# A change to a kernel

A Trainium2 kernel in raw Bass. Each change is traced through the code before it is run; then its result is given, and at the end why.

## The inputs

From the reference program:

~~~python
kernel_name = 'mk_seq_postln_d1_jaxref_r4_b59cee'
_drawn_inputs = setup_inputs
def setup_inputs(seed: int=0):
    np.random.seed(seed)
    _w = jnp.asarray
    def _L0_attn_setup():
        import jax, jax.numpy as jnp
        import numpy as np
        IN_FEATURES = 512
        HEAD_NUM = 64
        D = IN_FEATURES // HEAD_NUM
        SCALE = float(np.sqrt(D))
        key = jax.random.key(seed)
        ks = jax.random.split(key, 9)
        F = IN_FEATURES
        x = jax.random.normal(ks[0], (4, 256, F), dtype=jnp.float32)
        w = lambda k: jax.random.normal(k, (F, F), dtype=jnp.float32) * 0.02
        b = lambda k: jax.random.normal(k, (F,), dtype=jnp.float32) * 0.01
        return {'x': x, 'Wq': w(ks[1]), 'bq': b(ks[2]), 'Wk': w(ks[3]), 'bk': b(ks[4]), 'Wv': w(ks[5]), 'bv': b(ks[6]), 'Wo': w(ks[7]), 'bo': b(ks[8])}
    _L0_attn_in = _L0_attn_setup()
    def _L0_ffn_setup():
        import jax, jax.numpy as jnp
        import numpy as np
        TOPK = 6
        CAP = 256
        ROUTE_SCALE = 1.0
        key = jax.random.key(seed)
        k = jax.random.split(key, 6)
        B, T, C = (2, 512, 512)
        E, H, HS = (64, 64, 128)
        std = 0.01
        return {'x': jax.random.normal(k[0], (B, T, C), jnp.float32), 'w_gate': jax.random.normal(k[1], (C, E), jnp.float32) * std, 'w_shared_up': jax.random.normal(k[2], (C, 2 * HS), jnp.float32) * std, 'w_shared_down': jax.random.normal(k[3], (HS, C), jnp.float32) * std, 'w_up': jax.random.normal(k[4], (E, C, 2 * H), jnp.float32) * std, 'w_down': jax.random.normal(k[5], (E, H, C), jnp.float32) * std}
    _L0_ffn_in = _L0_ffn_setup()
    _d = {'L0_attn_x': _L0_attn_in['x'], 'L0_attn_Wq': _L0_attn_in['Wq'], 'L0_attn_bq': _L0_attn_in['bq'], 'L0_attn_Wk': _L0_attn_in['Wk'], 'L0_attn_bk': _L0_attn_in['bk'], 'L0_attn_Wv': _L0_attn_in['Wv'], 'L0_attn_bv': _L0_attn_in['bv'], 'L0_attn_Wo': _L0_attn_in['Wo'], 'L0_attn_bo': _L0_attn_in['bo'], 'L0_ffn_w_gate': _L0_ffn_in['w_gate'], 'L0_ffn_w_shared_up': _L0_ffn_in['w_shared_up'], 'L0_ffn_w_shared_down': _L0_ffn_in['w_shared_down'], 'L0_ffn_w_up': _L0_ffn_in['w_up'], 'L0_ffn_w_down': _L0_ffn_in['w_down']}
    _x0 = _d['L0_attn_x']
    _d['L0_attn_x'] = jax.random.normal(jax.random.fold_in(jax.random.key(seed), 1), (1, 2048, 512), dtype=_x0.dtype)
    del _x0
    return _d
def setup_inputs(seed=0):
    import zlib
    import numpy as np
    out = dict(_drawn_inputs(seed))
    spreads = {}
    factors = {'L0_attn_Wq': 8.0,
     'L0_attn_bq': 8.0,
     'L0_attn_Wk': 8.0,
     'L0_attn_bk': 8.0,
     'L0_attn_Wv': 7.693,
     'L0_attn_bv': 8.0,
     'L0_attn_Wo': 6.288,
     'L0_attn_bo': 5.907,
     'L0_ffn_w_gate': 8.0,
     'L0_ffn_w_shared_up': 8.0,
     'L0_ffn_w_shared_down': 8.0,
     'L0_ffn_w_up': 8.0,
     'L0_ffn_w_down': 8.0}
    for name, (base, spread) in spreads.items():
        noise = np.random.default_rng([zlib.crc32(name.encode()), seed]).standard_normal(out[name].shape)
        drawn = base * np.exp(spread * noise) if base else spread * noise
        out[name] = jnp.asarray(drawn.astype(out[name].dtype))
    for name, factor in factors.items():
        out[name] = (out[name] * factor).astype(out[name].dtype)
    return out
~~~

## The kernel

This version passes the check below. Parts that the changes do not touch are left out, as marked.

~~~python
from contextlib import ExitStack
import numpy as np
import concourse.bass as bass
from concourse import mybir
F32 = mybir.dt.float32
F32R = mybir.dt.float32r
BF16 = mybir.dt.bfloat16
U32 = mybir.dt.uint32
ALU = mybir.AluOpType
ACT = mybir.ActivationFunctionType
AX = mybir.AxisListType
P = 128
BANK = 512
# ... lines 14 to 24 left out
def build(nc, x, x_t, Wq, bq, Wk, bk, Wv, bv, Wo, bo, w_gate, w_sup, w_sdown, w_up, w_down, out):
    _, T, C = x.shape
    D = 64
    H = C // D
    SCALE = float(np.sqrt(8.0))
    E = w_gate.shape[2]
# ... lines 31 to 35 left out
    QC = 256
    QT = QC // P
# ... lines 38 to 45 left out
    with ctx:
        def sb(name, shape, dt=F32, stack=ctx):
            return stack.enter_context(nc.sbuf_tensor(name, shape, dt))
        def sem(name):
            return ctx.enter_context(nc.semaphore(name))
# ... lines 51 to 57 left out
        inv_hbm = hbm("inv_hbm", (2, P, QT))
        slots = [ctx.enter_context(nc.psum_tensor(f"slot{i}", [P, 2 * BANK], F32)) for i in range(3)]
        pv_acc = ctx.enter_context(nc.psum_tensor("pv_acc", [P, BANK], F32))
        misc = ctx.enter_context(nc.psum_tensor("misc", [P, BANK], F32))
        ident = sb("ident", [P, P])
# ... lines 63 to 77 left out
        w_raw[0] = sb("w_raw0", [P, KC, C + D], F32, raw_k)
# ... lines 79 to 91 left out
        before = sb("before", [P, P], BF16, att)
# ... lines 93 to 95 left out
        row_min = sb("row_min", [P, 2, QT, 2], F32, att)
        row_sum = sb("row_sum", [P, 2, QT, 2], F32, att)
        row_inv = sb("row_inv", [P, QT], F32, att)
# ... lines 99 to 101 left out
        w_hi[0], w_lo[0] = (sb(name, [P, KC, C + D], F32R, pro) for name in ("w_hi0", "w_lo0"))
# ... lines 103 to 106 left out
        prob = sb("prob", [P, 2, QT, T], F32, att)
# ... lines 108 to 113 left out
        resid = [sb(f"resid{i}", [P, WITH], F32, att) for i in range(QT)]
# ... lines 115 to 137 left out
        resid += [sb(f"resid{i}", [P, WITH], F32, att) for i in range(QT, 2 * QT)]
        att.close()
        NB, NY, NU, DEFER = 8, 4, 4, 3
        late = ExitStack()
        rows_all = sb("rows_all", [P, NB, 2, WITH])
        rows = [rows_all[:, i, :, :] for i in range(NB)]
        sup_w = sb("sup_w", [P, KC, 2 * HS])
        sdown_w = sb("sdown_w", [HS, C])
        sup_hi = sb("sup_hi", [P, KC, 2 * HS], F32R)
        sup_lo = sb("sup_lo", [P, KC, 2 * HS], F32R)
        behind = ExitStack()
        rows_behind = [sb(f"rows_behind_{part}", [P, KC, CAP], F32R, behind) for part in ("hi", "lo")]
        behind.close()
        up_pairs = [sb(f"up_pair{i}", [P, 2, KC, 2 * HE]) for i in range(NB // 2 - 1)]
        routings[1].over_turned(sb("x1_t_late", [P, KC, P], F32, late))
        late.close()
        up_pairs.append(sb(f"up_pair{NB // 2 - 1}", [P, 2, KC, 2 * HE]))
        rows_hi = [sb(f"rows_hi{i}", [P, KC, CAP], F32R) for i in range(2)]
        rows_lo = [sb(f"rows_lo{i}", [P, KC, CAP], F32R) for i in range(2)]
        gate_e = [sb(f"gate_e{i}", [P, CAP]) for i in range(2)]
        gate_g = [sb(f"gate_g{i}", [P, CAP]) for i in range(2)]
        hid = [sb(f"hid{i}", [P, CAP]) for i in range(2)]
        base = sb("base", [P, NT, C])
        moe = ExitStack()
        down_w = [sb(f"down_w{i}", [2 * HE, C], F32, moe) for i in range(NB // 2)]
        y_out = [sb(f"y_out{i}", [P, 2, C], F32, moe) for i in range(NY)]
        up_hi = [sb(f"up_hi{i}", [P, KC, 2 * HE], F32R, moe) for i in range(NU)]
        up_lo = [sb(f"up_lo{i}", [P, KC, 2 * HE], F32R, moe) for i in range(NU)]
        row_at = sb("row_at", [P, 2 * E], U32, moe)
        hit = [sb(f"hit{i}", [P, 2, 2, TOPK], U32, moe) for i in range(2)]
        NP, ND = 13 + DEFER, 6
        rows_hi.append(sb("rows_hi2", [P, KC, CAP], F32R, moe))
        rows_lo.append(sb("rows_lo2", [P, KC, CAP], F32R, moe))
        up_pairs += [sb(f"up_pair{i}", [P, 2, KC, 2 * HE], F32, moe) for i in range(NB // 2, 11)]
        down_w += [sb(f"down_w{i}", [2 * HE, C], F32, moe) for i in range(NB // 2, ND)]
        up_pairs += [sb(f"up_pair{i}", [P, 2, KC, 2 * HE], F32, moe) for i in range(11, 13)]
        moe.close()
        rows_hi.append(rows_behind[0])
        rows_lo.append(rows_behind[1])
        LATE_ROWS = (0, 1, 3)
        NG, BY_PE = 7, 3
        got = [sb(f"got{i}", [P, TOPK, C]) for i in range(NG)]
        f_stats = hid[0][:, 0:12].rearrange("p (t n) -> p t n", t=2)
        f_mv = hid[0][:, 12:12 + 2 * NT].rearrange("p (t n) -> p t n", n=2)
        f_rstd, f_shift = (hid[0][:, 44 + i * NT:44 + (i + 1) * NT] for i in range(2))
        g_const, g_join, g_bias, g_root, g_count = (sem(f"pool_{n}") for n in (
# ... lines 184 to 190 stand in the diff
        a_exp, a_pt, a_acc = (sem(f"act_{n}") for n in ("exp", "p_turned", "acc"))
        a_x1t, a_score = sem("act_x1_turned"), sem("act_score")
        a_suphi, a_rhi, a_uphi, a_gate, a_y = (sem(f"act_{n}") for n in ("sup_hi", "rows_hi", "up_hi", "gate", "y"))
        v_xlo, v_wlo, v_klo, v_qlo, v_vadd = (sem(f"dve_{n}") for n in ("x_lo", "w_lo", "k_lo", "q_lo", "v_add"))
        v_min, v_pt, v_sum, v_inv = (sem(f"dve_{n}") for n in ("min", "p_turned", "sum", "inverse"))
        v_resid, v_norm = sem("dve_resid"), sem("dve_norm")
        v_meas, v_route = [sem(f"dve_measure{j}") for j in range(2)], [sem(f"dve_route{j}") for j in range(2)]
        v_suplo, v_rlo, v_gate, v_hid, v_base = (sem(f"dve_{n}") for n in (
            "sup_lo", "rows_lo", "gate", "hid", "base"))
        v_acc, v_fin, a_out = sem("dve_acc"), sem("dve_final"), sem("act_out")
        a_diag, p_comb, v_rowat, v_code = sem("act_diag"), sem("pe_combined"), sem("dve_row_at"), sem("dve_code")
        d_x = [sem(f"dma_x{i}") for i in range(KC + 3)]
        d_w = [sem(f"dma_w{i}") for i in range(KC + 2)]
        d_bias, d_bv, d_once, d_wo, d_zero, d_sup = (sem(f"dma_{n}") for n in (
            "bias", "bv", "once", "wo", "zero", "sup"))
        d_qst, d_q = [sem(f"dma_q_store{i}") for i in range(2)], [sem(f"dma_q{i}") for i in range(2)]
        d_moved, d_feats, d_st, d_st_late = (sem(f"dma_{n}") for n in ("moved", "feats", "x1_store", "x1_store_late"))
        d_wo_last, p_part, v_part = sem("dma_wo_last_head"), sem("pe_proj_part"), sem("dve_resid_part")
        d_inv, d_spread, g_scaled = sem("dma_inverse_store"), sem("dma_inverse_spread"), sem("pool_scaled")
        d_scat = [sem(f"dma_scatter{j}") for j in range(2)]
        d_resid = [sem(f"dma_resid{j}") for j in range(QT)]
        SH = NT // 2 - DEFER
        NI = SH + E
        for d in range(DEFER):
            unused = base[:, 2 * (SH - 1 + d):2 * (SH + d), :].rearrange("p t n -> p (t n)")
            up_pairs.append(unused.rearrange("p (g k h) -> p g k h", g=2, k=KC))
        d_r, d_up = [sem(f"dma_rows{b}") for b in range(NB)], [sem(f"dma_up{b}") for b in range(NP)]
        d_down = [sem(f"dma_down{b}") for b in range(ND)]
        d_yzero, d_fill = sem("dma_y_zero"), sem("dma_zero_block")
        d_y = [sem(f"dma_y{b}") for b in range(NY)]
        d_got = [sem(f"dma_got{i}") for i in range(NG)]
        d_last = [sem(f"dma_got_last{i}") for i in range(3)]
        d_o, v_last = sem("dma_out"), sem("dve_last")
        STEPS, LAG = 4, 6
        LAST = NCH * H * STEPS
        NS = NT // 2
        V_LATE = 2
        def outputs_at(n):
            if n >= NI - 1:
                return range(n - 1, n)
            if n >= NI - 6:
                return range(n - 1, n + 1) if (n - SH) % 2 else range(n - 2, n) if n == NI - 6 else range(0)
            return range(n - 2, n) if n >= SH + 2 and (n - SH) % 2 == 0 else range(0)
        LEAD = 3
        def flips_at(n):
            if SH - 3 <= n < SH:
# ... lines 237 to 240 left out
        for s in range(0, LAST + LAG, 2):
            takes += [("turn", s - LAG), ("turn", s - LAG + 1)] if s >= LAG else []
            takes += [("scores", s), ("scores", s + 1)] if s < LAST else []
# ... lines 244 to 253 left out
        def slot_of_take(*take):
            return slots[place_of[take] % 3]
        def wait_bank(e, take, bank):
            if place_of[take] < 3:
                return
            kind, n = takes[place_of[take] - 3]
            if kind == "k":
                e.wait_ge(v_klo, 2 * n + 2)
            elif kind == "q":
                e.wait_ge(v_qlo, n + 1)
            elif kind == "v":
                e.wait_ge(v_vadd, n + 1)
            elif kind == "scores":
                e.wait_ge(v_min, n + 1)
            elif kind == "turn":
                e.wait_ge((a_pt, v_pt)[bank], n + 1)
            elif kind == "flip":
                e.wait_ge(v_rlo, n + 1)
            elif kind == "part":
                e.wait_ge(v_part, 2)
            elif kind == "up":
                e.wait_ge(v_hid, n + 1)
            elif n < SH or n >= NI:
                e.wait_ge(v_base, n + 1 if n < SH else n - E + 1)
            else:
                y_made(e, n - SH)
# ... lines 280 to 288 left out
        def hid_free(e, n):
            if n >= NI:
                e.wait_ge(p_down, max(NI, n - 1))
            elif n >= SH:
                pair = (n - SH) // 2
                e.wait_ge(p_down, SH - 1 + SH % 2 if pair == 0 else SH + 2 * (pair - 1))
            elif n >= 2:
# ... lines 296 to 301 left out
        def x_piece(i):
            return (0, slice(i, i + 1)) if i < KC else (i - KC + 1, slice(0, KC))
        def w_piece(i):
            return (0, slice(i, i + 1)) if i < KC else (i - KC + 1, slice(0, KC))
# ... lines 306 to 316 left out
        wo_last = resid[QT][:, 0:C]
# ... lines 318 to 328 left out
        def attention_over(e):
            e.wait_ge(p_scores, LAST)
            e.wait_ge(p_pv, NCH * H)
# ... lines 332 to 338 left out
        def width_of(m):
            return C + D if m == 0 else C
        def keys_of(h, half, bank):
            p, odd = divmod(h, 2)
            place = 2 * p if bank == 0 else 2 * p + 1 if odd else 2 * ((p - 1) % (H // 2)) + 1
            rows_at = slice(D, P) if odd != bank else slice(0, D)
            return rows_at, [k_rows[rows_at, place, part, half, :] for part in range(2)]
        def keys_under_rows(n):
            return min((2 * (n + 1) * WITH - 1) // T + 1, H - 1)
        def head_used(e, h):
            e.wait_ge(p_scores, (END * H + h) * STEPS + STEPS)
        def sent_of_chunk(c, j):
            return rows[NS - 1][:, j, :] if c == END else resid[c % 2 * QT + j][:, :]
# ... lines 352 to 370 left out
        def rows_free(e, b, g):
# ... lines 372 to 374 left out
            elif b < SH - 1 or b == NS - 1:
# ... lines 376 to 379 left out
        def load_rows(e, n):
# ... lines 381 to 386 left out
            elif n >= SH:
# ... lines 388 to 398 left out
        def load_up(e, pair):
# ... lines 400 to 404 left out
            elif pair >= NB // 2:
# ... lines 406 to 417 left out
            elif pair == NB // 2 - 1:
# ... lines 419 to 431 left out
        LAST_TILE, BESIDE, PIECES = NT - 1, NT - 4, 3
# ... lines 433 to 449 left out
        def sync(e):
# ... lines 451 to 485 left out
            def load_q(m):
                c, h = divmod(m, H)
                if m >= 2:
                    e.wait_ge(p_scores, 4 * (m - 2) + 4)
                src = q_hbm[h // 2, :, (h % 2) * D:(h % 2 + 1) * D, c * QC:(c + 1) * QC].rearrange("s c q -> c s q")
                for half in (slice(0, D), slice(D, P)):
                    e.dma_start(q_stack[m % 2][half, :, :].bitcast(F32), src).then_inc(d_q[m % 2], 16)
# ... lines 493 to 498 left out
            def store_x1(t, j):
                e.wait_ge(v_norm, t + 1)
                e.dma_start(x1_hbm[t * P:(t + 1) * P, :], resid[t % (2 * QT)][:, 0:C]).then_inc(
# ... lines 502 to 509 left out
            def load_resid(c, j):
                if c == END:
                    head_used(e, keys_under_rows(NS - 1))
                elif c >= 2:
                    e.wait_ge(d_scat[j], 16 * TOPK * (c - 1))
                    e.wait_ge(d_st, 16 * 2 * (c - 1))
                e.dma_start(rows_of_chunk(c, j), x_tiles[c * QT + j]).then_inc(d_resid[j], 16)
            def load_for_shared(s):
# ... lines 518 to 520 left out
                elif s == 27:
                    for j in range(QT):
                        load_resid(END, j)
                elif s == 25:
# ... lines 525 to 527 left out
                elif s == 29:
                    e.wait_ge(d_scat[0], 16 * TOPK * (END - 1))
                    e.wait_ge(d_st, 16 * (NT - 4))
                    for half in (slice(0, D), slice(D, P)):
                        e.dma_start(wo_last[half, :], Wo[D:P, KC - 1, :]).then_inc(d_wo_last, 16)
                elif s in (33, 35, 37):
# ... lines 534 to 539 left out
            def spread_inverse(m):
# ... lines 541 to 543 left out
                e.dma_start(inv_all[m % 2][0:D, :],
                            inv_hbm[m % 2].rearrange("p j -> (p j)").partition_broadcast(D)).then_inc(d_spread, 16)
            jobs = []
            for s in range(LAST + LAG + 4):
                mj, uj = divmod(s - LAG - 2, STEPS)
                if mj >= 0 and uj == STEPS - 1 and mj < LAST_HEAD:
# ... lines 550 to 552 left out
                    e.dma_start(moved[mj % 2][0:D, :], acc[D:P, :]).then_inc(d_moved, 16)
                mf, uf = divmod(s - LAG - 4, STEPS)
                if mf >= 0 and uf == STEPS - 1 and mf % 2 and mf < LAST_HEAD:
                    e.wait_ge(g_scaled, mf + 1)
                    e.dma_start(feats_of(mf // H)[D:P, (mf % H) // 2, :], moved[1][0:D, :]).then_inc(d_feats, 16)
# ... lines 558 to 560 left out
                elif 0 <= m < LAST_HEAD and u == 3:
# ... lines 562 to 576 left out
                elif s >= 2 * STEPS and s % STEPS == 1:
# ... lines 578 to 609 left out
            for u in range(NT):
# ... lines 611 to 614 left out
                else:
                    for i in range(PIECES):
                        two = slice(2 * i, 2 * i + 2)
# ... lines 618 to 621 left out
        def gpsimd(e):
            e.memset(ident[:, :], 0.0).then_inc(g_const, 1)
            e.wait_ge(g_const, 1)
            e.affine_select(out=ident[:, :], in_=ident[:, :], compare_op=ALU.not_equal, fill=1.0, base=0,
# ... lines 626 to 699 left out
            for s in range(LAST + LAG + 4):
# ... lines 701 to 711 left out
                if mj >= 0 and uj == STEPS - 1 and mj < LAST_HEAD:
                    joined = moved[mj % 2][0:D, :]
                    e.wait_ge(a_acc, mj + 1)
                    e.wait_ge(d_moved, 16 * (mj + 1))
                    e.tensor_tensor(joined, acc[0:D, :], joined, ALU.add).then_inc(g_join, 1)
# ... lines 717 to 721 left out
                    e.tensor_tensor(
                        (joined if mj % 2 else feats_of(c)[0:D, k, :]).rearrange("d (j p) -> d j p", j=QT),
                        joined.rearrange("d (j p) -> d j p", j=QT),
                        inv_all[mj % 2][0:D, :].rearrange("d (p j) -> d j p", j=QT), ALU.mult).then_inc(g_scaled, 1)
# ... lines 726 to 753 left out
            for n, part in enumerate(FINAL):
                tiles = slice(part.start, part.stop)
# ... lines 756 to 764 left out
        def scalar(e):
            def split_weights(i):
# ... lines 767 to 770 left out
                cols = slice(0, width_of(m))
# ... lines 772 to 782 left out
            for n in range(8):
# ... lines 784 to 787 left out
                for bank in range(2):
                    e.activation(k_rows[:, 2 * pair + bank, 0, g, :],
                                 slot_of_take("k", n)[:, bank * BANK:(bank + 1) * BANK], ACT.Identity,
                                 bias=bias_k[:, bank, pair:pair + 1]).then_inc(a_khi, 1)
# ... lines 792 to 796 left out
            for n in range(8):
# ... lines 798 to 801 left out
                e.activation(q_hi[g][:, :], slot_of_take("q", n)[:, :], ACT.Identity,
                             bias=bias_q[:, pair:pair + 1]).then_inc(a_qhi, 1)
            constants_in(e)
            def flip_x1(c, j):
                e.wait_ge(p_x1t, 2 * c + j + 1)
                if j and c < END:
                    e.wait_ge(v_route[0], K_ROUTE * c + 9)
                elif c and not j:
                    e.wait_ge(v_route[1], K_ROUTE * (c - 1) + 9)
                e.activation(routing_of(c, j).x1_t[:, :, :], bank_of(c, j)[:, :].rearrange("p (k q) -> p k q", k=KC),
                             ACT.Copy).then_inc(a_x1t, 1)
            def raise_score(c, j):
                e.wait_ge(p_gate, 2 * c + j + 1)
                e.activation(routing_of(c, j).score[:, :], bank_of(c, j)[:, 0:E], ACT.Exp,
                             scale=-1.0).then_inc(a_score, 1)
            def chunk_end(c):
                to = ticks()
                yield from to(P0 + 2)
                flip_x1(c, 0)
                yield from to(P0 + 4)
                raise_score(c, 0)
                yield from to(P1 + 2)
                flip_x1(c, 1)
                yield from to(P1 + 4)
                raise_score(c, 1)
                yield from to(P1 + 30)
            def last_end(c):
                to = ticks()
                flip_x1(c, 0)
                yield from to(after(-2, 1))
                raise_score(c, 0)
                yield from to(after(-1, 1))
                flip_x1(c, 1)
                yield from to(after(0, 1))
                raise_score(c, 1)
            jobs = []
            for s in range(LAST + LAG + 4):
                r = s - LAG
                m, u = divmod(r, STEPS)
                mj, uj = divmod(r - 2, STEPS)
                if mj >= 0 and uj == STEPS - 1:
                    e.wait_ge(p_pv, mj + 1)
                    if mj:
                        e.wait_ge(g_join, mj)
                    e.activation(acc[:, :], pv_acc[:, 0:QC], ACT.Copy).then_inc(a_acc, 1)
                if 0 <= r < LAST and r % 2 == 0:
                    if m >= 2:
# ... lines 849 to 855 stand in the diff
                if mv >= 0 and uv == STEPS - 1 and mv % H == H - 1 and mv // H < END:
                    jobs.append(chunk_end(mv // H))
                if s == LAST + 4:
                    e.wait_ge(d_sup, 32)
                    head_used(e, H - 1)
                    e.activation(sup_hi[:, :, :], sup_w[:, :, :], ACT.Copy).then_inc(a_suphi, 1)
                if 3 <= s < LAST + 3:
                    me, ue = divmod(s - 3, STEPS)
                    half, j = divmod(ue, QT)
                    e.wait_ge(v_min, 4 * me + 2 + j + 1)
                    keys = prob[:, me % 2, j, half * HALF:(half + 1) * HALF]
                    e.activation(keys, keys, ACT.Exp, bias=row_min[:, me % 2, j, 1:2], scale=-1.0,
                                 accum_out=row_sum[:, me % 2, j, half:half + 1]).then_inc(a_exp, 1)
                side_step(jobs)
            attention_over(e)
            jobs = [last_end(END)]
            side_step(jobs)
            for n in range(-LEAD, NI + 1):
                for f in flips_at(n):
                    e.wait_ge(p_flip, f + 1)
                    if f >= LEAD:
                        e.wait_ge(p_up, f - LEAD + 1)
                    e.activation(rows_hi[f % LEAD][:, :, :],
                                 slot_of_take("flip", f)[:, :].rearrange("p (k q) -> p k q", k=KC),
                                 ACT.Copy).then_inc(a_rhi, 1)
                for g in split_at(n):
                    e.wait_ge(d_up[g // 2 % NP], 16 * (g // 2 // NP + 1))
                    if g >= NU:
                        e.wait_ge(p_up, SH + g - NU + 1)
                    e.activation(up_hi[g % NU][:, :, :], up_w(g), ACT.Copy).then_inc(a_uphi, 1)
                side_step(jobs)
                i = n + 1
                if 0 <= i < NI:
                    o = i % 2
                    width, gate = up_parts(i)[:2]
                    e.wait_ge(p_up, i + 1)
                    if i >= 2:
                        e.wait_ge(v_hid, i - 1)
                    if i < SH:
                        e.activation(gate_e[o][0:width, :], gate, ACT.Tanh, scale=0.5).then_inc(a_gate, 1)
                    else:
                        e.activation(gate_e[o][0:width, :], gate, ACT.Silu).then_inc(a_gate, 1)
                side_step(jobs)
                for i in outputs_at(n):
                    e.wait_ge(p_down, y_pair(i))
                    y_free(e, i)
                    e.activation(y_out[i % NY][:, :, :],
                                 slot_of_take("down", i)[:, :].rearrange("p (t n) -> p t n", t=2),
                                 ACT.Copy).then_inc(a_y, 1)
                side_step(jobs)
            for d in range(DEFER):
                e.wait_ge(p_flip, NI + d + 1)
                e.wait_ge(p_up, NI)
                e.activation(rows_hi[LATE_ROWS[d]][:, :, :],
                             slot_of_take("flip", NI + d)[:, :].rearrange("p (k q) -> p k q", k=KC),
# ... lines 911 to 916 left out
            def make_diag(u):
                if u >= 2:
                    e.wait_ge(p_comb, u - 1)
                for i, k in enumerate(by_pe(u)):
                    e.activation(diag(u, i), ident[:, :], ACT.Copy, scale=weight_of[:, u, k:k + 1]).then_inc(a_diag, 1)
# ... lines 922 to 942 left out
        def up_parts(n):
            if n < SH or n >= NI:
                bank = slot_of_take("up", n)
                return HS, bank[:, CAP:2 * CAP], bank[:, 0:CAP], hid[n % 2][:, :]
            pair, odd = divmod(n - SH, 2)
            bank = (pv_acc, misc)[odd]
            return HE, bank[0:HE, 0:CAP], bank[HE:2 * HE, 0:CAP], hid[pair % 2][odd * HE:(odd + 1) * HE, :]
        def vector(e):
            def split_weights(i):
                m, ks = w_piece(i)
                e.wait_ge(a_whi, i + 1)
                cols = slice(0, width_of(m))
                e.tensor_tensor(w_lo[m % 2][:, ks, cols], w_raw[m][:, ks, :], w_hi[m % 2][:, ks, cols].bitcast(F32),
                                ALU.subtract).then_inc(v_wlo, 1)
            def split_x(i):
                g, ks = x_piece(i)
                four = slice(4 * g, 4 * g + 4)
# ... lines 960 to 969 left out
            for n in range(8):
                g, pair = divmod(n, H // 2)
                for bank in range(2):
                    e.wait_ge(a_khi, 2 * n + bank + 1)
                    e.scalar_tensor_tensor(
                        out=k_rows[:, 2 * pair + bank, 1, g, :],
                        in0=slot_of_take("k", n)[:, bank * BANK:(bank + 1) * BANK],
                        scalar=bias_k[:, bank, pair:pair + 1], in1=k_rows[:, 2 * pair + bank, 0, g, :].bitcast(F32),
# ... lines 978 to 983 left out
            for n in range(8):
                pair, g = divmod(n, 2)
                e.wait_ge(a_qhi, n + 1)
                e.scalar_tensor_tensor(
                    out=q_lo[g][:, :], in0=slot_of_take("q", n)[:, :], scalar=bias_q[:, pair:pair + 1],
                    in1=q_hi[g][:, :].bitcast(F32), op0=ALU.add, op1=ALU.subtract).then_inc(v_qlo, 1)
            e.wait_ge(d_bv, 16)
            def add_v(g):
# ... lines 992 to 995 left out
                e.tensor_tensor(v_all[:, 2 * g:2 * g + 2, :],
                                slot_of_take("v", g)[:, :].rearrange("p (t n) -> p t n", t=2),
# ... lines 998 to 1006 left out
            def add_part(j):
                bank = slot_of_take("part", 0)[:, 0:C] if j else misc[:, :]
# ... lines 1009 to 1011 left out
                e.tensor_tensor(to, bank, to, ALU.add).then_inc(v_part, 1)
# ... lines 1013 to 1107 left out
                measure(c, 0)
                normalize(c, 0)
                add_part(1)
                add_last(1)
                measure(c, 1)
                for j, choice, slots in ((0, after(-2, 1), after(-1, 2)), (1, after(0, 1), after(0, 3))):
                    yield from to(choice)
                    if j == 0:
                        normalize(c, 1)
                    for part in (score_experts, choose, mark, mark_any, write_codes):
                        part(c, j)
                    yield from to(slots)
                    for part in (pick_rank, find_place, find_slots):
                        part(c, j)
                yield from to(after(1, 1))
                for j in range(2):
                    for part in (sum_top, share, keep_weights):
                        part(c, j)
            def chunk_end(c):
                to = ticks()
                yield from to(14)
                add_resid(c, 0)
                yield from to(16)
                measure(c, 0)
                yield from to(18)
                add_resid(c, 1)
                yield from to(20)
                measure(c, 1)
                yield from to(P0)
                normalize(c, 0)
                yield from route(c, 0, to, P0)
                yield from to(P1)
                normalize(c, 1)
                yield from to(P1 + 4)
                keep_weights(c, 0)
                yield from route(c, 1, to, P1)
                yield from to(P1 + 28)
                keep_weights(c, 1)
                yield from to(P1 + 30)
            jobs = []
            for s in range(LAST + LAG + 4):
                side_step(jobs)
                r = s - LAG
                m, u = divmod(r, STEPS)
                if 0 <= r < LAST and r % 2 == 0:
                    if m >= 2:
# ... lines 1154 to 1160 stand in the diff
                    jobs.append(chunk_end(mv // H))
                if s == LAST + 5:
                    e.wait_ge(a_suphi, 1)
                    e.tensor_tensor(sup_lo[:, :, :], sup_w[:, :, :], sup_hi[:, :, :].bitcast(F32),
                                    ALU.subtract).then_inc(v_suplo, 1)
                if s < LAST:
                    ms, us = divmod(s, STEPS)
# ... lines 1168 to 1174 stand in the diff
                    e.tensor_scalar(
                        prob[:, ms % 2, j, half * HALF:(half + 1) * HALF], slot_of_take("scores", s)[:, :],
                        -1.0 / SCALE, first, ALU.mult, ALU.min,
                        accum_out=row_min[:, ms % 2, j, half:half + 1]).then_inc(v_min, 1)
                if s < V_LATE:
                    add_v(NS - V_LATE + s)
                if 0 <= r < LAST and u == 1:
                    e.wait_ge(a_exp, 4 * m + 4)
                    if m:
                        e.wait_ge(d_inv, 16 * m)
                    e.tensor_tensor(row_inv[:, :], row_sum[:, m % 2, :, 0], row_sum[:, m % 2, :, 1],
                                    ALU.add).then_inc(v_sum, 1)
                    e.wait_ge(v_sum, m + 1)
                    e.reciprocal(row_inv[:, :], row_inv[:, :]).then_inc(v_inv, 1)
                side_step(jobs)
            def add_base(n):
                group = group_of(n)
                e.wait_ge(p_down, n + 1)
                e.tensor_tensor(base[:, 2 * group:2 * group + 2, :],
                                slot_of_take("down", n)[:, :].rearrange("p (t n) -> p t n", t=2),
                                rows[rows_of_item(n)][:, :, 0:C], ALU.add).then_inc(v_base, 1)
            while jobs:
                side_step(jobs)
            attention_over(e)
            jobs = [last_end(END)]
            side_step(jobs)
            for n in range(-LEAD, NI + 1):
                for f in flips_at(n):
                    e.wait_ge(a_rhi, f + 1)
                    e.tensor_tensor(rows_lo[f % LEAD][:, :, :],
                                    slot_of_take("flip", f)[:, :].rearrange("p (k q) -> p k q", k=KC),
                                    rows_hi[f % LEAD][:, :, :].bitcast(F32), ALU.subtract).then_inc(v_rlo, 1)
                    if f < SH or (f - SH) % 2 == 0:
                        continue
                    pair, b = (f - SH) // 2, rows_of_item(f - 1)
                    e.tensor_tensor(hit[pair % 2][:, :, :, :], rows_all[:, b:b + 2, :, C:WITH].bitcast(U32),
                                    code_of[:, 2 * pair:2 * pair + 2].unsqueeze(2).unsqueeze(3).to_broadcast(
                                        [P, 2, 2, TOPK]), ALU.bitwise_xor).then_inc(v_rowat, 1)
                    e.wait_ge(v_rowat, 2 * pair + 1)
                    e.tensor_reduce(row_at[:, 4 * pair:4 * pair + 4],
                                    hit[pair % 2][:, :, :, :].rearrange("p i t k -> p (i t) k"), AX.X,
                                    ALU.min).then_inc(v_rowat, 1)
                side_step(jobs)
                i = n + 1
                if 0 <= i < NI:
                    o = i % 2
# ... lines 1221 to 1241 left out
            for d in range(DEFER):
                e.wait_ge(a_rhi, NI + d + 1)
                e.tensor_tensor(rows_lo[LATE_ROWS[d]][:, :, :],
                                slot_of_take("flip", NI + d)[:, :].rearrange("p (k q) -> p k q", k=KC),
# ... lines 1246 to 1269 left out
            for n, part in enumerate(FINAL):
                tiles, done = slice(part.start, part.stop), measured(n) - 2
# ... lines 1272 to 1290 left out
        def tensor(e):
            def three_products(dst, weights, moving, done=None, first=lambda k: None):
                for k in range(KC):
                    first(k)
                    for n, (a, b) in enumerate(((0, 0), (0, 1), (1, 0))):
                        made = e.matmul(dst, weights[a](k), moving[b](k), start=(k, n) == (0, 0),
                                        stop=(k, n) == (KC - 1, 2))
                if done is not None:
                    made.then_inc(done, 1)
            def project(name, n, g, pair, w, halves=(0, 1)):
                slot = slot_of_take(name, n)
                wait_bank(e, (name, n), 0)
                def operands(k):
                    if (name, n, half) == ("k", 0, 0):
                        e.wait_ge(v_wlo, k + 1)
                        e.wait_ge(v_xlo, k + 1)
                    elif k == 0:
                        e.wait_ge(v_xlo, KC + 2 * g + half)
                for half in halves:
                    first_col = pair * P + (half * D if name == "k" else 0)
                    cols = slice(first_col, first_col + P)
                    four = slice((2 * g + half) * 4, (2 * g + half + 1) * 4)
                    dst = slot[:, half * BANK:(half + 1) * BANK].rearrange("p (t q) -> p t q", t=4)
                    three_products(dst, [lambda k: w_hi[w][:, k, cols], lambda k: w_lo[w][:, k, cols]],
                                   [lambda k: x_hi[:, four, k, :], lambda k: x_lo[:, four, k, :]],
                                   (p_k if name == "k" else p_q) if half else None, operands)
            for half in range(2):
                for n in range(3):
                    project("k", n, 0, n, 0, (half,))
# ... lines 1320 to 1325 left out
            def make_v(g):
                wait_bank(e, ("v", g), 0)
                for t in range(2):
                    three_products(slot_of_take("v", g)[:, t * BANK:(t + 1) * BANK],
# ... lines 1330 to 1340 left out
            def out_project(c, j):
# ... lines 1342 to 1345 left out
                for k in range(KC):
                    made = e.matmul(bank_of(c, j)[:, :], feats_of(c)[:, k, j * P:(j + 1) * P], wo_sb[:, k, :],
                                    start=k == 0, stop=k == KC - 1)
                made.then_inc(p_proj, 1)
                reads_of(c, j).append((v_resid, 2 * c + j + 1))
            def part_bank(j):
                return slot_of_take("part", 0)[:, 0:C] if j else misc[:, :]
# ... lines 1353 to 1362 left out
            def project_even(j):
                head_out(e, LAST_HEAD - 1)
                e.matmul(part_bank(j), feats_of(END)[0:D, KC - 1, j * P:(j + 1) * P], wo_sb[0:D, KC - 1, :],
# ... lines 1366 to 1373 left out
            def turn_x1(c, j):
                e.wait_ge(v_norm, 2 * c + j + 1)
                wait_misc(reads_of(c, j))
                for k in range(KC):
                    made = e.transpose(bank_of(c, j)[:, k * P:(k + 1) * P], rows_of_chunk(c, j)[:, k * P:(k + 1) * P],
                                       ident[:, :])
                made.then_inc(p_x1t, 1)
                reads_of(c, j).append((a_x1t, 2 * c + j + 1))
            def gate_scores(c, j):
                wait_misc(reads_of(c, j))
                for k in range(KC):
                    made = e.matmul(bank_of(c, j)[:, 0:E], routing_of(c, j).x1_t[:, k, :], wg_sb[:, k, :],
                                    start=k == 0, stop=k == KC - 1)
                made.then_inc(p_gate, 1)
                reads_of(c, j).append((a_score, 2 * c + j + 1))
            def rank(c, j):
                bank = bank_of(c, j)
                e.wait_ge(v_route[j], K_ROUTE * c + 7)
                e.wait_ge(g_count, 2 * c + j)
                wait_misc(reads_of(c, j))
                e.matmul(bank[:, 0:E], before[:, :], routing_of(c, j).picked[:, :], start=True, stop=False)
                e.matmul(bank[:, 0:E], ones_bf[:, :], count_so_far[:, :], start=False, stop=True).then_inc(p_rank, 1)
                reads_of(c, j).append((v_route[j], K_ROUTE * c + 8))
            def last_end(c):
                to = ticks()
                project_even(0)
                project_last(0)
                project_pairs(1)
                project_even(1)
                turn_x1(c, 0)
                project_last(1)
                yield from to(after(-2, 1))
                gate_scores(c, 0)
                yield from to(after(-1, 1))
                turn_x1(c, 1)
                yield from to(after(-1, 2))
                rank(c, 0)
                yield from to(after(0, 1))
                gate_scores(c, 1)
                yield from to(after(0, 3))
                rank(c, 1)
            def chunk_end(c):
                to = ticks()
                yield from to(13)
                out_project(c, 0)
                yield from to(17)
                out_project(c, 1)
                for j, start in ((0, P0), (1, P1)):
                    yield from to(start + 1)
                    turn_x1(c, j)
                    yield from to(start + 3)
                    gate_scores(c, j)
# ... lines 1426 to 1443 stand in the diff
                slot, qs = slot_of_take("scores", s), q_stack[m % 2]
                e.wait_ge(d_q[m % 2], 32 * (m // 2 + 1))
                for n in range(2):
                    wait_bank(e, ("scores", s), n)
                for i, (of_q, of_k) in enumerate(((0, 0), (0, 1), (1, 0))):
                    for n in range(2):
                        at, keys = keys_of(m % H, half, n)
                        made = e.matmul(slot[:, n * BANK:(n + 1) * BANK], qs[at, of_q, j * P:(j + 1) * P], keys[of_k],
                                        start=i == 0, stop=i == 2)
                made.then_inc(p_scores, 1)
            jobs = []
            for s in range(LAST + LAG + 4):
# ... lines 1456 to 1463 stand in the diff
                    score(s + 1)
                    if s < V_LATE:
                        make_v(NS - V_LATE + s)
                        make_v(NS - V_LATE + s + 1)
                if s == LAST + 5:
                    project_pairs(0)
                if 0 <= r < LAST and u == STEPS - 1:
                    if m == 0:
                        e.wait_ge(v_vadd, NS)
                    else:
                        e.wait_ge(a_acc, m)
                    for kt in range(NT):
                        if kt % 4 == 0:
                            e.wait_ge(a_pt, STEPS * m + kt // 4 + 1)
                        elif kt % 4 == 2:
                            e.wait_ge(v_pt, STEPS * m + kt // 4 + 1)
                        half = slice(kt % 2 * D, (kt % 2 + 1) * D)
                        made = e.matmul(pv_acc[half, 0:QC], v_all[:, kt, m % H * D:(m % H + 1) * D],
                                        p_t[m % 2][kt // 4][:, kt % 4, :], start=kt < 2, stop=kt >= NT - 2)
                    made.then_inc(p_pv, 1)
                mv, uv = divmod(s - LAG - 1, STEPS)
                if mv >= 0 and uv == STEPS - 1 and mv % H == H - 1 and mv // H < END:
                    jobs.append(chunk_end(mv // H))
                side_step(jobs)
            def flip(f):
                view = slot_of_take("flip", f)[:, :].rearrange("p (k t q) -> p k t q", k=KC, t=2)
                if f == SH - 1:
                    e.wait_ge(v_norm, NT)
                else:
                    rows_in(e, f)
                wait_bank(e, ("flip", f), 0)
                wait_bank(e, ("flip", f), 1)
                for k in range(KC):
                    for t in range(2):
                        made = e.transpose(view[:, k, t, :], rows[rows_of_item(f)][:, t, k * P:(k + 1) * P], ident[:, :])
                made.then_inc(p_flip, 1)
            def rows_split(b):
                return [lambda k: rows_hi[b][:, k, :], lambda k: rows_lo[b][:, k, :]]
            def shared_up(i, b):
                e.wait_ge(v_rlo, i + 1)
                e.wait_ge(v_suplo, 1)
                wait_bank(e, ("up", i), 0)
                wait_bank(e, ("up", i), 1)
                for half in range(2):
                    cols = slice(half * HS, (half + 1) * HS)
                    three_products(slot_of_take("up", i)[:, half * CAP:(half + 1) * CAP],
                                   [lambda k: sup_hi[:, k, cols], lambda k: sup_lo[:, k, cols]], rows_split(b),
                                   p_up if half else None)
# ... lines 1512 to 1521 left out
            def shared_down(n):
                slot = slot_of_take("down", n)
# ... lines 1524 to 1526 left out
                for t in range(2):
                    made = e.matmul(slot[:, t * BANK:(t + 1) * BANK], hid[n % 2][:, t * P:(t + 1) * P],
                                    sdown_w[:, :], start=True, stop=True)
                made.then_inc(p_down, 1)
            def expert_down(items):
# ... lines 1532 to 1537 left out
                for t in range(2):
                    for i in items:
                        at = slice((i - SH) % 2 * HE, ((i - SH) % 2 + 1) * HE)
                        made = e.matmul(slot_of_take("down", i)[:, t * BANK:(t + 1) * BANK],
                                        hid[pair % 2][at, t * P:(t + 1) * P], down_w[pair % ND][at, :],
                                        start=True, stop=True)
                        if t:
                            made.then_inc(p_down, 1)
            jobs = [last_end(END)]
            side_step(jobs)
            for n in range(-LEAD, NI + 1):
# ... lines 1549 to 1555 left out
                elif SH <= n + 1 < NI:
# ... lines 1557 to 1571 left out
            for u in range(NT):
                if u >= 6:
                    e.wait_ge(v_acc, acc_before(u - 6) + 1)
                if u < BESIDE:
                    e.matmul(comb(u), ident[:, :], base[:, u, :], start=True, stop=False)
                for i, k in enumerate(by_pe(u)):
                    got_in(e, u, k)
                    e.wait_ge(a_diag, diag_before(u) + i + 1)
                    made = e.matmul(comb(u), diag(u, i), got[u % NG][:, k, :], start=i == 0 and u >= BESIDE,
                                    stop=k == by_pe(u)[-1])
                made.then_inc(p_comb, 1)
# ... lines 1583 to 1594 left out
def kernel(**inputs):
# ... lines 1596 to 1605 left out
    for name in _INS:
# ... lines 1607 to 1609 left out
        elif name == "L0_attn_bk":
            a = np.stack([a.reshape(-1, P).T, np.roll(a, -P // 2).reshape(-1, P).T], 1)
        elif name in _BLOCKED:
# ... lines 1613 to 1626 left out
~~~

## The check

Each version is built for the chip and then run in the instruction-level simulator with its race detector on. The run must end, and the outputs must be finite and agree with the reference within bounds. A version can fail by a data race, a semaphore race, a deadlock, NaN or inf, wrong values, a read of memory that it has not written, or a refusal by the build. The simulator fills memory that was never written with NaN and refuses most reads of bytes that still belong to an earlier tile. The race detector takes semaphore waits and drains, with what follows from them, as order. Queue order serves between TensorE's matmuls and transposes, except in the row-tile case below; on another engine it does not order a compute instruction's write after an earlier compute instruction's read, whatever the distance. It also counts as data races, when nothing orders them, two engines on one PSUM bank and 32-partition quadrant, reads included; two matmuls from different row tiles of one tiling mode into one bank and quadrant; and two Pool instructions in which different Q7 cores both read or both write the same 16 partitions, the cores being counted from each operand's start partition. A wait on an engine's compute instruction covers its earlier compute instructions. Most reads of SBUF or PSUM bytes last written under another tensor's name are refused, padding included.

## Change 1, to the kernel above

~~~diff
--- before.py
+++ after.py
@@ -184,7 +184,8 @@
             "const", "join", "bias", "root", "count"))
         g_wlo, g_froot, v_uplo = sem("pool_up_lo"), sem("pool_final_root"), sem("dve_up_lo")
         p_k, p_q, p_v = (sem(f"pe_{n}") for n in ("k", "q", "v"))
-        p_scores, p_turned, p_pv = (sem(f"pe_{n}") for n in ("scores", "turned", "pv"))
+        p_scores, p_pv = (sem(f"pe_{n}") for n in ("scores", "pv"))
+        p_turned = [sem(f"pe_turned{i}") for i in range(2)]
         p_proj, p_x1t, p_gate, p_rank = (sem(f"pe_{n}") for n in ("proj", "x1_turned", "gate", "rank"))
         p_flip, p_up, p_down = (sem(f"pe_{n}") for n in ("rows_turned", "up", "down"))
         a_xhi, a_whi, a_khi, a_qhi = (sem(f"act_{n}") for n in ("x_hi", "w_hi", "k_hi", "q_hi"))
@@ -849,7 +850,7 @@
                         e.wait_ge(p_pv, m - 1)
                     for i in range(2):
                         view = slot_of_take("turn", r + i)[:, :].rearrange("p (t q) -> p t q", t=4)
-                        e.wait_ge(p_turned, 2 * (r + i) + 1)
+                        e.wait_ge(p_turned[i], r + 1)
                         e.activation(p_t[m % 2][u + i][:, 0:2, :], view[:, 0:2, :], ACT.Copy).then_inc(a_pt, 1)
                 side_step(jobs)
                 mv, uv = divmod(s - LAG - 1, STEPS)
@@ -1154,7 +1155,7 @@
                         e.wait_ge(p_pv, m - 1)
                     for i in range(2):
                         view = slot_of_take("turn", r + i)[:, :].rearrange("p (t q) -> p t q", t=4)
-                        e.wait_ge(p_turned, 2 * (r + i) + 2)
+                        e.wait_ge(p_turned[i], r + 2)
                         e.tensor_copy(p_t[m % 2][u + i][:, 2:4, :], view[:, 2:4, :]).then_inc(v_pt, 1)
                 mv, uv = divmod(s - LAG - 1, STEPS)
                 if mv >= 0 and uv == STEPS - 1 and mv % H == H - 1 and mv // H < END:
@@ -1168,7 +1169,8 @@
                     half, j = divmod(us, QT)
                     e.wait_ge(p_scores, s + 1)
                     if ms >= 2:
-                        e.wait_ge(p_turned, 2 * ((ms - 2) * 4 + 2 * half + 1) + 2)
+                        for i in range(2):
+                            e.wait_ge(p_turned[i], (ms - 2) * 4 + 2 * half + 2)
                     if half:
                         e.wait_ge(v_min, s - 1)
                     first = row_min[:, ms % 2, j, 0:1] if half else 3.0e38
@@ -1426,18 +1428,24 @@
                     yield from to(start + 14)
                     rank(c, j)
                 yield from to(P1 + 30)
-            def turn(r):
+            def turn_two(r):
                 m, u = divmod(r, STEPS)
-                view = slot_of_take("turn", r)[:, :].rearrange("p (t q) -> p t q", t=4)
-                wait_bank(e, ("turn", r), 0)
-                wait_bank(e, ("turn", r), 1)
+                views = [slot_of_take("turn", r + i)[:, :].rearrange("p (t q) -> p t q", t=4) for i in range(2)]
+                for i in range(2):
+                    for bank in range(2):
+                        wait_bank(e, ("turn", r + i), bank)
                 e.wait_ge(a_exp, 4 * m + 2 * (u // 2) + 2)
-                for t in range(4):
-                    for j in range(QT):
-                        made = e.transpose(view[:, t, j * P:(j + 1) * P],
-                                           prob[:, m % 2, j, (4 * u + t) * P:(4 * u + t + 1) * P], ident[:, :])
-                    if t % 2:
-                        made.then_inc(p_turned, 1)
+                for swap in range(2):
+                    for t in range(4):
+                        for j in range(QT):
+                            for side in range(2):
+                                i, rows_at = side ^ swap, slice(side * D, (side + 1) * D)
+                                made = e.transpose(
+                                    views[i][:, t, j * P + side * D:j * P + (side + 1) * D],
+                                    prob[rows_at, m % 2, j, (4 * (u + i) + t) * P:(4 * (u + i) + t + 1) * P],
+                                    ident[rows_at, rows_at])
+                                if swap and t % 2 and j:
+                                    made.then_inc(p_turned[i], 1)
             def score(s):
                 m, u = divmod(s, STEPS)
                 half, j = divmod(u, QT)
@@ -1456,8 +1464,7 @@
                 r = s - LAG
                 m, u = divmod(r, STEPS)
                 if 0 <= r < LAST and r % 2 == 0:
-                    turn(r)
-                    turn(r + 1)
+                    turn_two(r)
                 side_step(jobs)
                 if s < LAST and s % 2 == 0:
                     score(s)
~~~

### Trace

1. The diff, in order:
 - Semaphores: `p_turned` becomes a list of two, `pe_turned0` and `pe_turned1`.
 - ScalarE turn copy: waits `p_turned[i] >= r + 1` before reading columns t=0,1 (bank 0) of the turn slot.
 - VectorE turn copy: waits `p_turned[i] >= r + 2` before reading t=2,3 (bank 1).
 - VectorE score evacuation into `prob[:, ms % 2]`: waits both lists' entries at `(ms-2)*4 + 2*half + 2`.
 - TensorE: `turn(r)` becomes `turn_two(r)`, with 64-row transposes alternating between two slots, using `prob[rows_at]`, `ident[rows_at, rows_at]` and 64-column outputs.
 - The TensorE main loop calls `turn_two(r)` once in place of two turns.

2. Shapes. For side 0, `rows_at` is 0:64, the input is [64, 128] and the identity is [64, 64]. The output `views[i][:, t, j*128 : j*128+64]` is [128, 64]. For side 1, the rows are 64:128, the identity block is `ident[64:128, 64:128]`, and the output columns are j*128+64 to j*128+128. Row q of `prob` lands in column q, as before. The diagonal block of an identity is an identity. Everything is fp32 and the destination is PSUM. The operands start at partition 0 or 64, which are legal row positions. Shapes and values hold.

3. Coverage. For i=0, swap 0 gives side 0 and swap 1 gives side 1, so view 0 gets both column halves for every t and j. For i=1, swap 0 gives side 1 and swap 1 gives side 0. Each view gets 16 writes of 64 columns, 1024 columns in all. Complete. A transpose's `first_mm` clears bits and not data, as the Trainium skill's PSUM page has it, so the half written in swap 0 survives swap 1.

4. Counts. Increments occur for `swap and t % 2 and j`, that is swap=1, j=1, t in {1,3}. Each i gets 2 per pair. At r=0, ScalarE waits 1 and VectorE waits 2 on each. At r=2, entries go from 2 to 4 and the waits are 3 and 4. In the middle, at r=100, the prior total is 100 and the waits are 101 and 102. At the last pair, r=LAST-2, the final value is LAST and the VectorE wait is LAST. These agree.

5. Does the ScalarE read of bank 0 meet a TensorE write? The count r+1 for view i comes at swap=1, t=1, j=1. After it view i is written only at t=2,3, which is bank 1 (t*256 from 512). For i=0 the increment is on a side-1 matmul, while view 0's swap-0 writes were side 0; a wait on an engine's compute instruction covers its earlier compute instructions. The read is ordered. VectorE's bank 1 read follows the last write in the same way.

6. Reuse of `prob`. For ms=2, half=0, the wait is 2 on both entries, so pair r=0 is finished; it read key tiles 0 to 7, the first half. For half=1 the wait is 4, so pair r=2 is finished. For ms=3, half 0, the wait is 6, the end of pair r=4. Correct for each.

7. Does taking both bank waits up front create a cycle? Takes alternate turn, turn, scores, scores. Turn C waits for the second turn of the previous pair (`a_pt`, `v_pt`). Turn C' waits for the first scores take of the previous pair (`v_min`). Those scores were issued two steps earlier, and VectorE evacuates them in its earlier loop trips without needing the present turn. `a_exp` asks for 4m + 2(u//2) + 2 as before. No cycle appears.

8. Semaphore race between the two row positions? In swap 1, `p_turned[1]` is incremented only by side 0 and `p_turned[0]` only by side 1. Each semaphore is fed by one row tile, so its two increments keep an order.

9. Which banks do the two row tiles write? Each transpose contracts over K=64, so side 0 runs in the row tile at 0 and side 1 in the row tile at 64, both with 128 output columns in one tiling mode. The output spans partitions 0:128, hence all four quadrants.
 - Swap 0, t=0, j=0: row tile 0 writes slot A bank 0, and row tile 64 writes slot B bank 0. Adjacent instructions use different banks; clean.
 - Swap 0, t=3, j=1: row tile 0 writes A bank 1, and row tile 64 writes B bank 1.
 - Swap 1, t=0, j=0: side 0 has i=1, so row tile 0 writes B bank 0. Side 1 has i=0, so row tile 64 writes A bank 0.

10. What orders row tile 64's swap-0 writes to B bank 0 (t=0,1) before row tile 0's swap-1 write to B bank 0? The last such write, at t=1, j=1, side 1, is the eighth transpose issued. The swap-1 write is the seventeenth. Between them are only transposes of both row tiles; no `wait_ge`, no increment (none carries `then_inc` while swap=0) and no drain. The interval has no full-height matmul either. The bytes are disjoint (columns 448:512 against 0:64), but the bank and quadrants are the same.

11. Does issue order close it? The tensor engine page of the Trainium skill says matmuls start and end in program order, yet its PSUM page says that two TensorE writes from different row tiles into one bank and quadrant at once collide, and that software must synchronise them. The check states that queue order does not serve across row tiles. The pair in step 10 therefore stays unordered. The same holds for A bank 0 (row tile 0 in swap 0, row tile 64 in swap 1) and for bank 1 of both slots.

12. Do the existing row-tiled matmuls have such a pair? In `score`, `keys_of` gives bank 0 and bank 1 opposite row halves, so one slot's bank sees one row tile within a take. The next take of that slot follows `wait_bank`, whose semaphore comes from an evacuation that waited for TensorE. `expert_down` also gives each row half its own slot. Only `turn_two` puts both row tiles into a bank without a wait between.

13. Weighing. Shapes, coverage, counts, `prob` reuse and slot waits hold. The unordered row-tile pairs in the first call, `turn_two(0)`, arise on every schedule and come at the swap boundary. The spacing of nine instructions is distance and not order. The forecast is a PSUM bank race between row tiles; the doubt is whether that spacing is treated as enough.

Verdict before the run: it fails with a data race (chance of passing: 17 in 100).

### Result

The version failed with a data race.

~~~text
PsumBankConflict: PSUM bank conflict (core 0): PE WRITE(slot1) and the earlier PE WRITE(slot1) both use PSUM bank 2, partitions 0-31, and nothing orders them: the earlier instruction is PE instruction #620 and engine PE is only synchronized with PE instructions through #606. PSUM collision: two Tensor Engine matmuls from different row tiles (stationary operands at SBUF partitions 64 and 0, tiling mode 64x128) write the same PSUM bank quadrant (partitions 0-127 and 0-127) without ordering. The PE array runs different row tiles of one tiling mode concurrently; on trn2 this is NRT error 1004 (PSUM_COLLISION) at 4 or more fp32 columns per matmul and silently wrong sums at 1-2 columns.
Prior Instruction I-9923 :  PE Matmult out=[dt.float32@slot1_set+448:[[1024, 128], [1, 64]]] in=[dt.float32@ident_set+8256:[[128, 64], [1, 64]], dt.float32@prob_set+526976:[[8192, 64], [1, 128]]] start_tensor_calc=True stop_tensor_calc=True is_transpose=True tile_size=(64, 128) tile_position=(64, 0) 
Current Instruction I-9932 :  PE Matmult out=[dt.float32@slot1_set:[[1024, 128], [1, 64]]] in=[dt.float32@ident_set:[[128, 64], [1, 64]], dt.float32@prob_set+512:[[8192, 64], [1, 128]]] start_tensor_calc=True stop_tensor_calc=True is_transpose=True tile_size=(64, 128) tile_position=(0, 0) 
~~~

## Trying a fix

Steps 10 and 11 found this fault. I-9923 is the eighth transpose of `turn_two(0)`, row tile 64 at `slot1` column 448; I-9932 is the seventeenth, row tile 0 at column 0, both in PSUM bank 2. Between the two swaps TensorE must wait for its own last swap-0 transpose.

~~~diff
--- before.py
+++ after.py
@@ -187,4 +187,5 @@
         p_scores, p_pv = (sem(f"pe_{n}") for n in ("scores", "pv"))
         p_turned = [sem(f"pe_turned{i}") for i in range(2)]
+        p_swap = sem("pe_swap")
         p_proj, p_x1t, p_gate, p_rank = (sem(f"pe_{n}") for n in ("proj", "x1_turned", "gate", "rank"))
         p_flip, p_up, p_down = (sem(f"pe_{n}") for n in ("rows_turned", "up", "down"))
@@ -1447,4 +1448,7 @@
                                 if swap and t % 2 and j:
                                     made.then_inc(p_turned[i], 1)
+                    if not swap:
+                        made.then_inc(p_swap, 1)
+                        e.wait_ge(p_swap, r // 2 + 1)
             def score(s):
                 m, u = divmod(s, STEPS)
~~~

Each call adds one to `p_swap` on its sixteenth transpose and waits for `r // 2 + 1`, which covers every swap-0 write of both row tiles before either bank changes tile. All increments come from row tile 64, each after the previous wait, and the awaited transpose is already queued, so neither a semaphore race nor a deadlock follows. One more semaphore should fit. The remaining doubt is a fault hidden behind the first, in the 64-row transposes or the `p_turned` counts. Chance of passing: 88 in 100.

The patched version passed the check.

The run confirms that one completion wait between the swaps orders the row tiles' writes; the patched version was not run on a chip. It cures the fault but adds more order than needed: swap 1's bank 0 writes also wait for swap 0's bank 1 transposes (t=2 and 3). The alternation of row tiles within each swap stays.

## Why change 1 failed

A PSUM bank and quadrant that passes from one row tile to another of the same tiling mode needs a completion wait, direct or through another engine's semaphore, or an explicit drain, because queue order does not serve across row tiles. The check's text states it. Before the change each transpose was full-height, so queue order between TensorE instructions served.

The Trainium skill's PSUM page says that different row tiles may not access one bank at the same time, measured as error 1004. Whether eight transposes in between always keep such a pair apart on a chip was not run, and nothing printed guarantees it.

The trace in hindsight. The forecast was right, by the real cause. Steps 9 to 11 decided it, and step 10 named the reported pair.

Step 13 is loose in "The spacing of nine instructions": 17 - 8 = 9 is the difference in position, and eight instructions lie between.

Step 12 says "`expert_down` also gives each row half its own slot"; `slot_of_take("down", i)` is taken per item, but the lines that fill `takes` for these items are left out, so this rests on a guess. Its "Only `turn_two`" also passes over the 64-row matmul of `project_even`; the lines of `project_last`, which follows it, are left out, so that claim is not shown by the printed code either. Step 7's alternation of turns and scores is printed in the two `takes +=` lines; only what left-out lines 244 to 253 may add to it is unseen.

The result settles the doubt of step 13: the spacing is not taken as order. The patched version's passing run agrees with the counts of step 4, which the repair leaves alone.

To carry over. When full-height TensorE transposes or matmuls are split into row tiles, list for each PSUM bank and quadrant which row tile writes it, and find a completion wait, direct or through another engine's semaphore, or an explicit drain, at every change between row tiles of one tiling mode; queue position does not order them.
